# A change to a kernel

A Trainium2 kernel in raw Bass. Each change is traced through the code before it is run; then its result is given, and at the end why.

## The inputs

The reference program's inputs, by name, type and shape:

~~~text
L0_attn_a_x: float32 [8, 512, 1024]
L0_attn_a_wq_w: float32 [1024, 1024]
L0_attn_a_wq_b: float32 [1024]
L0_attn_a_wk_w: float32 [32, 1024]
L0_attn_a_wk_b: float32 [32]
L0_attn_a_wv_w: float32 [32, 1024]
L0_attn_a_wv_b: float32 [32]
L0_attn_a_wo_w: float32 [1024, 1024]
L0_attn_a_wo_b: float32 [1024]
L0_attn_b_w_down: float32 [128, 1024]
L0_attn_b_b_down: float32 [128]
L0_attn_b_w_up: float32 [1024, 128]
L0_attn_b_b_up: float32 [1024]
L0_attn_b_gate1: float32 []
L0_attn_b_hy_in_w: float32 [552, 128]
L0_attn_b_hy_conv_w: float32 [288, 1, 7]
L0_attn_b_hy_conv_b: float32 [288]
L0_attn_b_hy_dt_bias: float32 [4]
L0_attn_b_hy_A_log: float32 [4]
L0_attn_b_hy_D: float32 [4]
L0_attn_b_hy_fcD_w: float32 [4, 256]
L0_attn_b_hy_norm_w: float32 [256]
L0_attn_b_hy_out_w: float32 [128, 256]
L0_ffn_W_base: float32 [1024, 1024]
L0_ffn_b_base: float32 [1024]
L0_ffn_enc0: float32 [32, 1024]
L0_ffn_enc1: float32 [8, 1024]
L0_ffn_coefs0: float32 [3, 1024, 32]
L0_ffn_coefs1: float32 [3, 1024, 8]
L0_ffn_mask0: bool [3, 1024, 32]
L0_ffn_mask1: bool [3, 1024, 8]
~~~

## The kernel

This version passes the check below. Parts that the changes do not touch are left out, as marked.

~~~python
from contextlib import ExitStack
import concourse.bass as bass
from concourse import mybir
P = 128
EPS = 1e-5
ALU = mybir.AluOpType
ACT = mybir.ActivationFunctionType
AX = mybir.AxisListType
F32 = mybir.dt.float32
F32R = mybir.dt.float32r
BF16 = mybir.dt.bfloat16
U8 = mybir.dt.uint8
def attention_program(nc, x, wq_t, wkv_t, wo_t, bq, bkv, kv_scale, bo, ident, ident_b, causal_b, wq_split, x1):
    BATCH, T, D = x.shape
    HEAD = wkv_t.shape[1] // 4
    TILES, CH = T // P, D // P
    GROUPS, GH = D // P, P // HEAD
    HALF = 512
    KROWS = 3 * HEAD
    FIT = [min(GH, TILES // (i + 1)) for i in range(TILES)]
    IN_GROUP = [(i, range(j, j + FIT[i])) for i in range(TILES) for j in range(0, GH, FIT[i])]
# ... lines 22 to 29 stand in the diff
        i, heads = IN_GROUP[u % PER_GROUP]
        return u // PER_GROUP, i, heads, (i + 1) * P
    def finishing(s, at):
        return s // PER_GROUP - 1 if s >= PER_GROUP and s % PER_GROUP == at else None
    with ExitStack() as ctx:
        def sb(name, shape, dt=F32):
            return ctx.enter_context(nc.sbuf_tensor(name, shape, dt))
        def sem(name):
            return ctx.enter_context(nc.semaphore(name))
        wo_hi, wo_lo = sb("wo_hi", [P, CH, D], F32R), sb("wo_lo", [P, CH, D], F32R)
        wkv_hi, wkv_lo = sb("wkv_hi", [P, CH, P], F32R), sb("wkv_lo", [P, CH, P], F32R)
        wq_hi, wq_lo = sb("wq_hi", [P, CH, P], F32R), sb("wq_lo", [P, CH, P], F32R)
        x_ring = sb("x_ring", [P, 2, D])
# ... lines 43 to 55 stand in the diff
        stats, mean_var = sb("stats", [P, 2, 2, 6]), sb("mean_var", [P, 2, 2])
        var_eps, inv_std, neg_half = sb("var_eps", [P, 2]), sb("inv_std", [P, 2]), sb("neg_half", [P, 1])
        bo_rows = sb("bo_rows", [P, D])
        bq_sb, bkv_sb, kvs_sb, bkv_scaled = sb("bq_sb", [P, CH]), sb("bkv_sb", [P, 1]), sb("kvs_sb", [P, 1]), sb("bkv_scaled", [P, 1])
        ident_sb, identb_sb, causal_sb = sb("ident_sb", [P, P]), sb("identb_sb", [P, P], BF16), sb("causal_sb", [P, P], BF16)
        ps = ctx.enter_context(nc.psum_tensor("ps_attn", [P, 8, HALF], F32))
        params_in, stage_in, stage_used, staged_hi, staged_lo = (sem("params_in"), [sem("stage_in_0"), sem("stage_in_1")], sem("stage_used"),
# ... lines 63 to 69 stand in the diff
        WQ_STAGED = 1 + CH
        def stage(n):
            s = r_ring[:, n % 2, :]
            return s.rearrange("p (c m) -> p c m", c=CH) if n == 0 else s
        with nc.Block() as block:
            @block.sync
            def _(sp):
                params = [(ident_sb[:, :], ident), (identb_sb[:, :], ident_b), (causal_sb[:, :], causal_b),
                          (bo_rows[:, :], bo), (bq_sb[:, :], bq), (bkv_sb[:, :], bkv), (kvs_sb[:, :], kv_scale)]
                for dst, src in params:
                    sp.dma_start(dst, src).then_inc(params_in, DMA)
                for n, (src, _, _) in enumerate(staged):
                    if n >= 2:
                        sp.wait_ge(staged_lo, n - 1)
                    sp.dma_start(stage(n), src).then_inc(stage_in[n % 2], DMA)
                    if n == WQ_STAGED - 1:
                        sp.wait_ge(staged_lo, WQ_STAGED)
                        for c in range(CH):
                            for part, w in ((0, wo_hi), (1, wo_lo)):
                                sp.dma_start(wq_split[part, :, :, c, :].rearrange("g p m -> p g m"),
                                             w[:, c, :].bitcast(F32).rearrange("p (g m) -> p g m", g=GROUPS)).then_inc(wq_out, DMA)
                        sp.wait_ge(wq_out, 2 * CH * DMA)
# ... lines 92 to 98 stand in the diff
            @block.scalar
            def _(act):
                for n, (_, hi, _) in enumerate(staged):
                    act.wait_ge(stage_in[n % 2], DMA * (n // 2 + 1))
                    if n == WQ_STAGED:
                        act.wait_ge(wq_out, 2 * CH * DMA)
                    nc.scalar.copy(hi, stage(n)).then_inc(staged_hi, 1)
                act.wait_ge(bkv_ready, 1)
                act.wait_ge(params_in, 7 * DMA)
            @block.vector
            def _(dve):
                for n, (_, hi, lo) in enumerate(staged):
                    dve.wait_ge(staged_hi, n + 1)
                    nc.vector.tensor_tensor(lo, stage(n), hi.bitcast(F32), ALU.subtract).then_inc(staged_lo, 1)
                dve.wait_ge(setup_done, 2)
                dve.wait_ge(params_in, 7 * DMA)
            @block.tensor
            def _(pe):
                pe.wait_ge(params_in, 7 * DMA)
                pe.wait_ge(staged_lo, len(staged))
        row_sems = []
        def row_sem(name):
            row_sems.append(sem(name))
            return row_sems[-1]
        x_in, stats_done, mv_done, eps_done, std_done, xn_done = ([row_sem("x_in_0"), row_sem("x_in_1")], row_sem("stats_done"), row_sem("mv_done"),
                                                                  row_sem("eps_done"), row_sem("std_done"), row_sem("xn_done"))
# ... lines 125 to 131 stand in the diff
        pt_ready, pt_done, av_done, ohi_done, olo_done = (row_sem("pt_ready"), row_sem("pt_done"), row_sem("av_done"),
                                                          row_sem("ohi_done"), row_sem("olo_done"))
        r_in, r_bias, y_ready, y_used, x1_done, x1_out = ([row_sem("r_in_0"), row_sem("r_in_1")], row_sem("r_bias"), row_sem("y_ready"), row_sem("y_used"),
# ... lines 135 to 141 stand in the diff
                    def load_x(t):
                        if t >= 2:
# ... lines 144 to 161 stand in the diff
                        sp.dma_start(r_ring[:, t % 2, :], x[b, t * P:(t + 1) * P, :]).then_inc(r_in[t % 2], DMA)
# ... lines 163 to 183 stand in the diff
                        store(0)
                        load_r(2)
# ... lines 186 to 199 stand in the diff
                        pool.wait_ge(mv_done, t + 1)
                        nc.gpsimd.tensor_scalar(var_eps[:, t % 2:t % 2 + 1], mean_var[:, t % 2, 1:2], EPS, None,
                                                ALU.add).then_inc(eps_done, 1)
                        pool.wait_ge(eps_done, t + 1)
                        nc.gpsimd.tensor_tensor(inv_std[:, t % 2:t % 2 + 1], var_eps[:, t % 2:t % 2 + 1], neg_half[:, :],
                                                ALU.pow).then_inc(std_done, 1)
                    def widen(g):
                        pool.wait_ge(inv_done, g + 1)
                        if g:
                            pool.wait_ge(olo_done, g)
                        nc.gpsimd.tensor_copy(att[:, :].rearrange("p (i j d) -> p i j d", i=TILES, j=GH),
                                              inv_den[:, g % 2, :, :, None].to_broadcast([P, TILES, GH, HEAD])).then_inc(wide_done, 1)
                    def add_bias(t):
# ... lines 213 to 223 stand in the diff
                    if b is not None:
                        widen(GROUPS - 1)
                    if nxt is not None:
                        inv_sqrt(2)
# ... lines 228 to 242 stand in the diff
                            act.wait_ge(att_done, g)
                        nc.scalar.copy(inv_rows[:, :], ps[:, PROJ, :]).then_inc(spread_done, 1)
                    def finish_high(g):
                        act.wait_ge(att_done, g + 1)
                        nc.scalar.copy(at_hi[:, g, :], att[:, :]).then_inc(ohi_done, 1)
                    def x_high(t):
                        for h in range(2):
                            act.wait_ge(xt_ready, 2 * t + h + 1)
# ... lines 251 to 256 stand in the diff
                                act.wait_ge(inv_done, g - 1)
                            act.wait_ge(max_done, s + 1)
                            if s >= P_RING:
                                act.wait_ge(pt_ready, s - P_RING + 1)
                            for m, j in enumerate(heads):
                                exp = nc.scalar.activation(probs[:, s % P_RING, m * n:(m + 1) * n],
# ... lines 263 to 274 stand in the diff
                        finish_copy(GROUPS - 1)
                    if nxt is not None:
                        x_high(1)
                    if b is not None:
                        finish_high(GROUPS - 1)
                    if nxt is not None:
# ... lines 281 to 297 stand in the diff
                            dve.wait_ge(wide_done, g - 1)
                        nc.vector.reciprocal(inv_den[:, g % 2, :, :], den[:, g % 2, :, :]).then_inc(inv_done, 1)
                    def finish_scale(g):
                        dve.wait_ge(av_done, (g + 1) * PER_GROUP)
                        dve.wait_ge(spread_done, g + 1)
                        if g:
                            dve.wait_ge(olo_done, g)
                        nc.vector.tensor_tensor(att[:, :], ps[:, 6 + g % 2, :], inv_rows[:, :], ALU.mult).then_inc(att_done, 1)
                    def finish_low(g):
                        dve.wait_ge(ohi_done, g + 1)
                        nc.vector.tensor_tensor(at_lo[:, g, :], att[:, :], at_hi[:, g, :].bitcast(F32),
                                                ALU.subtract).then_inc(olo_done, 1)
                    def moments(t):
                        dve.wait_ge(x_in[t % 2], (t // 2 + 1) * DMA)
# ... lines 312 to 315 left out
                    def normalise(t):
                        dve.wait_ge(mv_done, t + 1)
                        dve.wait_ge(std_done, t + 1)
                        nc.vector.tensor_scalar(x_ring[:, t % 2, :], x_ring[:, t % 2, :], mean_var[:, t % 2, 0:1],
                                                inv_std[:, t % 2:t % 2 + 1], ALU.subtract, ALU.mult).then_inc(xn_done, 1)
                    def x_low(t):
                        for h in range(2):
                            dve.wait_ge(xhi_done, 2 * t + h + 1)
                            cols = (slice(None), slice(4 * h, 4 * h + 4), slice(t * P, (t + 1) * P))
                            nc.vector.tensor_tensor(xn_lo[cols], ps[:, XT0 + h, :].rearrange("p (c t) -> p c t", t=P),
                                                    xn_hi[cols].bitcast(F32), ALU.subtract).then_inc(xlo_done, 1)
                    def add_residual(t):
                        dve.wait_ge(r_bias, t + 1)
                        for h in range(2):
                            dve.wait_ge(y_ready, 2 * t + h + 1)
                            half = r_ring[:, t % 2, h * HALF:(h + 1) * HALF]
                            add = nc.vector.tensor_tensor(half, ps[:, h, :], half, ALU.add)
                            if h == 0:
                                add.then_inc(y_used, 1)
                            else:
                                add.then_inc(x1_done, 1)
                    if b is not None:
                        for s in range(UNITS + T_LAG):
                            if s < UNITS:
                                g, i, heads, n = unit(s)
                                dve.wait_ge(s_ready, s + 1)
                                nc.vector.tensor_reduce(neg_max[:, s % STAT, 0:len(heads)],
                                                        ps[:, s % S_RING, 0:n * len(heads)].rearrange("p (j k) -> p j k", k=n),
                                                        AX.X, ALU.max, negate=True).then_inc(max_done, 1)
# ... lines 345 to 355 stand in the diff
                                if (done := finishing(s, INV_AT)) is not None:
                                    finish_inverse(done)
                                if (done := finishing(s, SCALE_AT)) is not None:
# ... lines 359 to 361 left out
                                if nxt is not None and s // PER_GROUP == GROUPS - 1 and s % PER_GROUP in (3, 4, 5, 6):
                                    tile, part = divmod(s % PER_GROUP - 3, 2)
                                    (normalise if part else moments)(tile)
                        finish_inverse(GROUPS - 1)
                    elif nxt is not None:
# ... lines 367 to 369 left out
                    if nxt is not None:
                        x_low(0)
                        x_low(1)
                    if b is not None:
                        finish_scale(GROUPS - 1)
                        finish_low(GROUPS - 1)
                    if nxt is not None:
# ... lines 377 to 381 left out
                    if nxt is not None:
                        x_low(2)
                    if b is not None:
                        add_residual(1)
# ... lines 386 to 399 stand in the diff
                    if b is not None:
                        add_residual(2)
                        add_residual(3)
                @block.tensor
                def _(pe):
                    def split_product(out, a_hi, a_lo, b_hi, b_lo, first, last):
                        nc.tensor.matmul(out, a_hi, b_hi, start=first, stop=False)
                        nc.tensor.matmul(out, a_lo, b_hi, start=False, stop=False)
                        return nc.tensor.matmul(out, a_hi, b_lo, start=False, stop=last)
# ... lines 409 to 415 stand in the diff
                                mm.then_inc(q_ready, 1)
                    def finish_spread(g):
                        pe.wait_ge(wide_done, g + 1)
                        pe.wait_ge(qlo_done, min(g + 2, GROUPS - 1))
                        if g:
                            pe.wait_ge(spread_done, g)
                        for i in range(TILES):
                            mm = nc.tensor.matmul(ps[:, PROJ, i * P:(i + 1) * P], att[:, i * P:(i + 1) * P], ident_sb[:, :],
                                                  start=True, stop=True)
                        mm.then_inc(spread_ready, 1)
                    def transposes(t):
                        pe.wait_ge(xn_done, t + 1)
                        for h in range(2):
                            if t:
                                pe.wait_ge(xlo_done, 2 * (t - 1) + h + 1)
                            for c in range(4):
                                mm = nc.tensor.transpose(ps[:, XT0 + h, c * P:(c + 1) * P],
                                                         x_ring[:, t % 2, (4 * h + c) * P:(4 * h + c + 1) * P], ident_sb[:, :])
                            mm.then_inc(xt_ready, 1)
                    def output(t):
                        for h in range(2):
# ... lines 437 to 441 left out
                            for c in range(CH):
                                if t == 0 and h == 0 and c >= CH - 2:
                                    pe.wait_ge(olo_done, c + 1)
                                tok = slice(t * P, (t + 1) * P)
                                out = slice(h * HALF, (h + 1) * HALF)
                                mm = split_product(ps[:, h, :], at_hi[:, c, tok], at_lo[:, c, tok], wo_hi[:, c, out],
                                                   wo_lo[:, c, out], c == 0, c == CH - 1)
                            mm.then_inc(y_ready, 1)
                    if b is not None:
                        for s in range(UNITS + AV_LAG):
# ... lines 452 to 458 stand in the diff
                                    cols = ps[:, s % S_RING, m * n:(m + 1) * n]
                                    nc.tensor.matmul(cols, q_stack[:, g % 2, j, i * P:(i + 1) * P], k_stack[:, 0:n],
                                                     start=True, stop=False)
                                    mm = nc.tensor.matmul(cols[:, n - P:n], identb_sb[:, :], causal_sb[:, :], start=False, stop=True)
                                mm.then_inc(s_ready, 1)
                                q_unit = s % PER_GROUP
                                if q_unit < Q_UNITS and g + 1 < GROUPS:
                                    if q_unit == 0 and g:
                                        pe.wait_ge(qlo_done, g)
                                        if g >= 2:
                                            pe.wait_ge(spread_done, g - 1)
                                    q_part(g + 1, range(q_unit * CH // Q_UNITS, (q_unit + 1) * CH // Q_UNITS))
                                if (done := finishing(s, SPREAD_AT)) is not None:
                                    finish_spread(done)
                            if T_LAG <= s < UNITS + T_LAG:
                                u = s - T_LAG
                                g, i, heads, n = unit(u)
                                pe.wait_ge(exp_done, u + 1)
                                if u >= T_RING:
                                    pe.wait_ge(pt_done, u - T_RING + 1)
                                for k in range(n * len(heads) // P):
                                    mm = nc.tensor.transpose(ps[:, 4 + u % T_RING, k * P:(k + 1) * P],
                                                             probs[:, u % P_RING, k * P:(k + 1) * P], ident_sb[:, :])
                                mm.then_inc(pt_ready, 1)
                            if s >= AV_LAG:
                                u = s - AV_LAG
                                g, i, heads, n = unit(u)
                                pe.wait_ge(pt_done, u + 1)
                                if u % PER_GROUP == 0 and g >= 2:
# ... lines 488 to 497 stand in the diff
                    if b is not None:
                        finish_spread(GROUPS - 1)
                    if nxt is not None:
# ... lines 501 to 503 left out
                    if nxt is not None:
                        transposes(2)
                    if b is not None:
                        output(1)
# ... lines 508 to 525 stand in the diff
            nc.all_engine_barrier(sems_to_clear=range(row_sems[0].num, row_sems[-1].num + 1))
        row(None, 0)
        with nc.Fori(0, BATCH - 1) as b:
            row(b, b + 1)
        row(BATCH - 1, None)
def mixer_program(nc, x1, w, c, out):
    L, T, D = x1.shape
    PB = P // L
    TILES = 4
    STEPS = T // (PB * TILES)
    CH = D // P
    HALF = 512
    COLS = TILES * P
    DM = 128
    DIN, NH, DST, TAPS = 2 * DM, 4, 16, 7
    HD = DIN // NH
    C_ROW = 32
# ... lines 543 to 546 left out
    DMA = 16
    NORMS = [(1, 0), (1, 1), (2, 0), (1, 2), (2, 1), (1, 3), (2, 2), (2, 3), (3, 0), (3, 1), (3, 2), (3, 3)]
    KIND2 = [e for e, (k, _) in enumerate(NORMS) if k == 2]
    GEMMS = [e for e, (k, _) in enumerate(NORMS) if k != 2]
    Y0, XT0, DOWN, UP0 = 0, 2, 4, 5
    with ExitStack() as ctx:
        def sb(name, shape, dt=F32):
            return ctx.enter_context(nc.sbuf_tensor("m_" + name, shape, dt))
# ... lines 555 to 590 left out
        ps = ctx.enter_context(nc.psum_tensor("ps_mixer", [P, 8, HALF], F32))
        PARAMS = (len(names) + len(con) + 3) * DMA
# ... lines 593 to 599 left out
        with nc.Block() as block:
            @block.sync
            def _(sp):
                for n in names:
                    sp.dma_start(par[n][:], w[n]).then_inc(params_in, DMA)
                for n in con:
                    sp.dma_start(con[n][:], c[n]).then_inc(params_in, DMA)
                for dst, n in ((enc, "enc"), (coef, "coefs"), (mask, "masks")):
                    sp.dma_start(dst[:], w[n]).then_inc(params_in, DMA)
                for n in range(2 * CH + 1):
                    if 2 <= n < CH + 2:
                        if n - 2 < CH - 1:
                            sp.wait_ge(basis_part, n - 1)
                        else:
                            sp.wait_ge(basis_ready, 2)
                    elif n >= CH + 2:
                        sp.wait_ge(sum_done, n - CH - 1)
                    src = (c["dft_t"][n * P:(n + 1) * P, :] if n < CH else
                           w["base_t"][(n - CH) * P:(n - CH + 1) * P, :] if n < 2 * CH else w["down_t"])
                    sp.dma_start(stage(n), src).then_inc(stage_in[n % 2], DMA)
            @block.gpsimd
            def _(pool):
# ... lines 622 to 626 left out
            def _(act):
# ... lines 628 to 630 left out
                for n in range(CH + 1):
                    act.wait_ge(sum_done, n + 1)
                    if n < CH:
                        nc.scalar.copy(w_hi[:, n, :], xn[:, n % 2, :]).then_inc(whi_done, 1)
                    else:
                        nc.scalar.copy(wd_hi[:, :, :], xn[:, n % 2, :].rearrange("p (c m) -> p c m", c=CH)).then_inc(whi_done, 1)
            @block.vector
            def _(dve):
# ... lines 639 to 641 left out
                nc.vector.tensor_tensor(wsum[:, :, :], wsum3[:, :, 0, :], wsum3[:, :, 1, :], ALU.add).then_inc(wsum_step, 1)
                for n in range(2, EXPERTS):
                    dve.wait_ge(wsum_step, n)
                    nc.vector.tensor_tensor(wsum[:, :, :], wsum[:, :, :], wsum3[:, :, n, :], ALU.add).then_inc(
                        wsum_done if n == EXPERTS - 1 else wsum_step, 1)
                dve.wait_ge(gate_exp, 1)
                nc.vector.tensor_scalar(keep[:, :], alpha[:, :], 1.0, None, ALU.add).then_inc(small, 1)
# ... lines 649 to 651 left out
                nc.vector.tensor_scalar(keep[:, :], alpha[:, :], -1.0, 1.0, ALU.mult, ALU.add).then_inc(small, 1)
                nc.vector.tensor_scalar(skip[:, :], alpha[:, :], 1.0, None, ALU.add).then_inc(small, 1)
# ... lines 654 to 660 left out
                for n in range(CH + 1):
                    dve.wait_ge(stage_in[(n + CH) % 2], DMA * ((n + CH) // 2 + 1))
                    if n >= 2:
                        dve.wait_ge(wlo_done, n - 1)
                    if n < CH:
                        dve.wait_ge(delta_ready, 2 * (n + 1))
                        nc.vector.scalar_tensor_tensor(xn[:, n % 2, :].rearrange("p (h n) -> p h n", h=2),
                                                       ps[:, 2 + 2 * (n % 2):4 + 2 * (n % 2), :], SCALING,
                                                       stage(n + CH).rearrange("p (h n) -> p h n", h=2), ALU.mult, ALU.add
# ... lines 670 to 673 left out
                    if n < CH:
                        nc.vector.tensor_tensor(w_lo[:, n, :], xn[:, n % 2, :], w_hi[:, n, :].bitcast(F32),
                                                ALU.subtract).then_inc(wlo_done, 1)
                    else:
                        nc.vector.tensor_tensor(wd_lo[:, :, :], xn[:, n % 2, :].rearrange("p (c m) -> p c m", c=CH),
                                                wd_hi[:, :, :].bitcast(F32), ALU.subtract).then_inc(wlo_done, 1)
            @block.tensor
            def _(pe):
                pe.wait_ge(wsum_done, 1)
                for n in range(CH):
                    pe.wait_ge(stage_in[n % 2], DMA * (n // 2 + 1))
# ... lines 685 to 704 left out
        stats_done, mv_done, eps_done, std_done, xn_done, post_done, up_bias = (
            step_sem("stats_done"), step_sem("mv_done"), step_sem("eps_done"), step_sem("std_done"), step_sem("xn_done"),
# ... lines 707 to 726 left out
        with nc.Fori(0, STEPS) as i:
            with nc.Block(no_gpsimd_drain=True) as block:
                @block.sync
                def _(sp):
                    for t in range(TILES):
                        sp.dma_start(xs[:, t, :], x1_v[i, t]).then_inc(x_in[t], DMA)
                    for t in range(TILES):
                        sp.wait_ge(y_added, 2 * (TILES + t + 1))
                        sp.dma_start(out_v[i, t], xs[:, t, :]).then_inc(out_sent, DMA)
                    sp.wait_ge(out_sent, TILES * DMA)
                @block.gpsimd
                def _(pool):
                    def inv_sqrt(e):
                        pool.wait_ge(mv_done, e + 1)
                        s = slice(e % 2, e % 2 + 1)
                        nc.gpsimd.tensor_scalar(var_eps[:, s], mean_var[:, e % 2, 1:2], EPS, None, ALU.add).then_inc(eps_done, 1)
                        pool.wait_ge(eps_done, e + 1)
                        nc.gpsimd.tensor_tensor(inv_std[:, s], var_eps[:, s], neg_half[:, 0:1], ALU.pow).then_inc(std_done, 1)
                    def post(e):
                        kind, t = NORMS[e]
                        pool.wait_ge(xn_done, e + 1)
                        if kind == 2:
                            nc.gpsimd.tensor_tensor(xs[:, t, :], xs[:, t, :], xn[:, e % 2, :], ALU.add).then_inc(up_bias, 1)
                            pool.wait_ge(up_bias, KIND2.index(e) + 1)
                        b = par["up_b"] if kind == 2 else par["base_b"]
                        nc.gpsimd.tensor_tensor(xs[:, t, :], xs[:, t, :], b[:, :], ALU.add).then_inc(post_done, 1)
                    def softplus(q):
# ... lines 754 to 762 left out
                        then(nc.gpsimd.tensor_scalar(t, s2, 1.0 / 13, 1.0 / 11, ALU.mult, ALU.add))
                        for n in (9, 7, 5, 3, 1):
                            then(nc.gpsimd.tensor_tensor(t, t, s2, ALU.mult))
                            then(nc.gpsimd.tensor_scalar(t, t, 1.0 / n, None, ALU.add))
                        nc.gpsimd.tensor_tensor(sp_log[:, :, :], t, s, ALU.mult).then_inc(sp_done, 1)
                    def hydra_inv_std(q):
                        pool.wait_ge(sq_done, TILES * (q + 1))
                        nc.gpsimd.tensor_scalar(y_std[:, :], sum_sq[:, :], 1.0 / DIN, EPS, ALU.mult, ALU.add).then_inc(ystd_done, 1)
# ... lines 771 to 789 left out
                def _(act):
                    def x_high(e):
                        for h in range(2):
                            act.wait_ge(xt_ready, 2 * e + h + 1)
                            nc.scalar.copy(xt_hi[:, e % 2, 4 * h:4 * h + 4, :],
                                           ps[:, XT0 + h, :].rearrange("p (c t) -> p c t", t=P)).then_inc(xhi_done, 1)
                    def gelu(e):
                        t = NORMS[e][1]
                        act.wait_ge(down_ready, KIND2.index(e) + 1)
                        nc.scalar.activation(h_mid[:, t * P:(t + 1) * P], ps[:, DOWN, 0:P], ACT.Gelu,
                                             bias=par["down_b"][:, :]).then_inc(h_done, 1)
                    def hydra(q):
                        for m in range(3):
                            rows = slice(0, P if m < 2 else C_ROW + DST)
                            act.wait_ge(xbc_ready, 3 * q + m + 1)
                            nc.scalar.activation(conv[rows, m, :], ps[rows, 4 + m, :], ACT.Identity, bias=par["conv_b"][rows, m:m + 1],
                                                 scale=par["conv_w"][rows, m, TAPS - 1:TAPS]).then_inc(tap0_done, 1)
# ... lines 807 to 827 left out
                        for k in range(2):
                            act.wait_ge(yf_ready, 2 * q + k + 1)
                            nc.scalar.copy(yn_feat[:, k, :], ps[:, 4 + k, :]).then_inc(yf_done, 1)
                        if q == 0:
                            act.wait_ge(o_ready, 1)
                            nc.scalar.copy(h_next[:, :], ps[:, 6, :]).then_inc(h_new, 1)
# ... lines 834 to 845 left out
                def _(dve):
                    def norm(e):
                        kind, t = NORMS[e]
                        if kind == 1:
                            dve.wait_ge(x_in[t], DMA)
# ... lines 851 to 859 left out
                        dve.wait_ge(std_done, e + 1)
# ... lines 861 to 863 left out
                        nc.vector.tensor_scalar(xn[:, e % 2, :], xs[:, t, :], mean_var[:, e % 2, 0:1], inv_std[:, e % 2:e % 2 + 1],
                                                ALU.subtract, ALU.mult).then_inc(xn_done, 1)
                    def x_low(e):
                        for h in range(2):
                            dve.wait_ge(xhi_done, 2 * e + h + 1)
                            part = (slice(None), e % 2, slice(4 * h, 4 * h + 4), slice(None))
                            nc.vector.tensor_tensor(xt_lo[part], ps[:, XT0 + h, :].rearrange("p (c t) -> p c t", t=P),
                                                    xt_hi[part].bitcast(F32), ALU.subtract).then_inc(xlo_done, 1)
                    def add(e):
                        t, g = NORMS[e][1], GEMMS.index(e)
                        dve.wait_ge(post_done, e + 1)
                        for h in range(2):
                            dve.wait_ge(y_ready, 2 * g + h + 1)
                            half = xs[:, t, h * HALF:(h + 1) * HALF]
                            nc.vector.tensor_tensor(half, ps[:, Y0 + h, :], half, ALU.add).then_inc(y_added, 1)
# ... lines 879 to 884 left out
                    def hydra(q):
# ... lines 886 to 892 left out
                        for j in range(1, TAPS):
                            for m in range(3):
# ... lines 895 to 898 left out
                                rows = slice(0, P if m < 2 else C_ROW + DST)
# ... lines 900 to 1011 left out
                def _(pe):
# ... lines 1013 to 1021 left out
                    def split_product(out, a_hi, a_lo, b_hi, b_lo, first, last):
                        nc.tensor.matmul(out, a_hi, b_hi, start=first, stop=False)
                        nc.tensor.matmul(out, a_lo, b_hi, start=False, stop=False)
                        return nc.tensor.matmul(out, a_hi, b_lo, start=False, stop=last)
                    def gemm(e):
                        g, s = GEMMS.index(e), e % 2
                        pe.wait_ge(xlo_done, 2 * (e + 1))
                        for h in range(2):
                            if g:
                                pe.wait_ge(y_added, 2 * (g - 1) + h + 1)
                            cols = slice(h * HALF, (h + 1) * HALF)
# ... lines 1033 to 1051 left out
                    def hydra(q):
# ... lines 1053 to 1083 left out
                        for t in range(TILES):
                            cols = slice(t * P, (t + 1) * P)
# ... lines 1086 to 1100 left out
                        for t in range(TILES):
# ... lines 1102 to 1104 left out
                            for n in range(NH):
                                cols = slice(n * HD, (n + 1) * HD)
# ... lines 1107 to 1156 left out
def kernel(**inputs):
# ... lines 1158 to 1164 left out
    att = {n[len("L0_attn_a_"):]: v for n, v in a.items() if n.startswith("L0_attn_a_")}
# ... lines 1166 to 1168 left out
    L, T, D = x.shape
# ... lines 1170 to 1173 left out
    DST = (hyd["hy_in_w"].shape[0] - 2 * DIN - 2 * NH) // 2
    TAPS = hyd["hy_conv_w"].shape[2]
    C_ROW = 32
    def rows(v, n=P):
# ... lines 1178 to 1230 left out
    at, mx, cn = declare(attn, "in_a_"), declare(mix, "in_m_"), declare(consts, "in_c_")
    out = nc.dram_tensor("out_0", x.shape, F32, kind="ExternalOutput").ap()
    wq_split = nc.dram_tensor("wq_split", (2, D // P, P, D // P, P), F32).ap()
    x1 = nc.dram_tensor("x1", x.shape, F32).ap()
# ... lines 1235 to 1239 left out
~~~

## The check

Each version is built for the chip and then run in the instruction-level simulator with its race detector on. The run must end, and the outputs must be finite and agree with the reference within bounds. A version can fail by a data race, a semaphore race, a deadlock, NaN or inf, wrong values, a read of memory that it has not written, or a refusal by the build. The simulator fills memory that was never written with NaN and refuses most reads of bytes that still belong to an earlier tile. The race detector takes semaphore waits and drains, with what follows from them, as order. Queue order serves between TensorE's matmuls and transposes, except in the row-tile case below; on another engine it does not order a compute instruction's write after an earlier compute instruction's read, whatever the distance. It also counts as data races, when nothing orders them, two engines on one PSUM bank and 32-partition quadrant, reads included; two matmuls from different row tiles of one tiling mode into one bank and quadrant; and two Pool instructions in which different Q7 cores both read or both write the same 16 partitions, the cores being counted from each operand's start partition. A wait on an engine's compute instruction covers its earlier compute instructions. Most reads of SBUF or PSUM bytes last written under another tensor's name are refused, padding included.

## Change 1, to the kernel above

~~~diff
--- before.py
+++ after.py
@@ -22,8 +22,9 @@
     PER_GROUP = len(IN_GROUP)
     UNITS = GROUPS * PER_GROUP
     S_RING, P_RING, T_RING, STAT = 3, 3, 2, 8
+    V_HI, V_LO = 3 * HEAD, 7 * HEAD
     T_LAG, AV_LAG = 2, 3
-    PROJ, XT0 = 3, 4
+    KV, PROJ, XT0 = 2, 3, 4
     Q_UNITS = 4
     INV_AT, SPREAD_AT, COPY_AT, SCALE_AT, HIGH_AT, LOW_AT = 2, 6, 7, 8, 8, 9
     def unit(u):
@@ -43,13 +44,11 @@
         r_ring = sb("r_ring", [P, 2, D])
         xn_hi, xn_lo = sb("xn_hi", [P, CH, T], F32R), sb("xn_lo", [P, CH, T], F32R)
         at_hi, at_lo = sb("at_hi", [P, CH, T], F32R), sb("at_lo", [P, CH, T], F32R)
-        q_hi, q_lo = sb("q_hi", [P, T], F32R), sb("q_lo", [P, T], F32R)
         q_stack = sb("q_stack", [KROWS, 2, GH, T], F32R)
         k_stack = sb("k_stack", [KROWS, T], F32R)
-        kv = sb("kv", [P, T])
-        v_pad = sb("v_pad", [P, TILES, 7 * HEAD])
+        v_pad = sb("v_pad", [P, TILES, 11 * HEAD], F32R)
         probs = sb("probs", [P, P_RING, T])
-        probs_t = sb("probs_t", [P, T_RING, T])
+        pt_hi, pt_lo = sb("pt_hi", [P, T_RING, T], F32R), sb("pt_lo", [P, T_RING, T], F32R)
         neg_max = sb("neg_max", [P, STAT, GH])
         den, inv_den = sb("den", [P, 2, TILES, GH]), sb("inv_den", [P, 2, TILES, GH])
         inv_rows, att = sb("inv_rows", [P, T]), sb("att", [P, T])
@@ -63,7 +62,6 @@
                                                                  sem("staged_hi"), sem("staged_lo"))
         wq_out, setup_done, bkv_ready = sem("wq_out"), sem("setup_done"), sem("bkv_ready")
         DMA = 16
-        STACK_DMAS = 3 * GH
         staged = [(wkv_t.rearrange("(c p) m -> p c m", p=P), wkv_hi[:, :, :], wkv_lo[:, :, :])]
         for w in (wq_t, wo_t):
             staged += [(w[c * P:(c + 1) * P, :], wo_hi[:, c, :], wo_lo[:, c, :]) for c in range(CH)]
@@ -92,7 +90,7 @@
             @block.gpsimd
             def _(pool):
                 nc.gpsimd.memset(neg_half[:, :], -0.5).then_inc(setup_done, 1)
-                nc.gpsimd.memset(v_pad[:, :, :], 0.0).then_inc(setup_done, 1)
+                nc.gpsimd.memset(v_pad[:, :, :].bitcast(F32), 0.0).then_inc(setup_done, 1)
                 pool.wait_ge(params_in, 7 * DMA)
                 nc.gpsimd.tensor_tensor(bkv_scaled[:, :], bkv_sb[:, :], kvs_sb[:, :], ALU.mult).then_inc(bkv_ready, 1)
                 pool.wait_ge(setup_done, 2)
@@ -125,7 +123,9 @@
         xt_ready, xhi_done, xlo_done = row_sem("xt_ready"), row_sem("xhi_done"), row_sem("xlo_done")
         kv_ready, kv_done, khi_done, k_done, vt_ready, v_done = (row_sem("kv_ready"), row_sem("kv_done"), row_sem("khi_done"),
                                                                  row_sem("k_done"), row_sem("vt_ready"), row_sem("v_done"))
-        wq_in, q_ready, qhi_done, qlo_done, qs_in = row_sem("wq_in"), row_sem("q_ready"), row_sem("qhi_done"), row_sem("qlo_done"), row_sem("qs_in")
+        vhi_done, pthi_done = row_sem("vhi_done"), row_sem("pthi_done")
+        wq_in, q_ready, qhi_done, qlo_done, qre_done = (row_sem("wq_in"), row_sem("q_ready"), row_sem("qhi_done"), row_sem("qlo_done"),
+                                                        row_sem("qre_done"))
         s_ready, max_done, exp_done, inv_done, wide_done, spread_ready, spread_done, att_done = (
             row_sem("s_ready"), row_sem("max_done"), row_sem("exp_done"), row_sem("inv_done"), row_sem("wide_done"), row_sem("spread_ready"),
             row_sem("spread_done"), row_sem("att_done"))
@@ -135,7 +135,9 @@
                                                           row_sem("x1_done"), [row_sem("x1_out_0"), row_sem("x1_out_1")])
         def row(b, nxt):
             def q_count(g):
-                return g if b is not None else 1
+                return g if b is not None else g - GROUPS + 1
+            def wq_count(g):
+                return g - 1 if b is not None else g - GROUPS + 1
             with nc.Block(no_gpsimd_drain=True) as block:
                 @block.sync
                 def _(sp):
@@ -144,18 +146,10 @@
                             sp.wait_ge(xt_ready, 2 * (t - 1))
                         sp.dma_start(x_ring[:, t % 2, :], x[nxt, t * P:(t + 1) * P, :]).then_inc(x_in[t % 2], DMA)
                     def load_wq(g):
+                        if b is not None or g > GROUPS:
+                            sp.wait_ge(q_ready, q_count(g - 1))
                         for part, w in ((0, wq_hi), (1, wq_lo)):
                             sp.dma_start(w[:, :, :].bitcast(F32), wq_split[part, g % GROUPS]).then_inc(wq_in, DMA)
-                    def stack(g):
-                        sp.wait_ge(qhi_done, q_count(g))
-                        if 2 <= g < GROUPS:
-                            sp.wait_ge(s_ready, (g - 1) * PER_GROUP)
-                        sp.wait_ge(qlo_done, q_count(g))
-                        for j in range(GH):
-                            rows = slice(j * HEAD, (j + 1) * HEAD)
-                            for place, src in ((0, q_hi), (1, q_lo), (2, q_hi)):
-                                sp.dma_start(q_stack[place * HEAD:(place + 1) * HEAD, g % 2, j, :].bitcast(F32),
-                                             src[rows, :].bitcast(F32)).then_inc(qs_in, DMA)
                     def load_r(t):
                         if t >= 2:
                             sp.wait_ge(x1_out[t % 2], (t // 2) * DMA)
@@ -163,21 +157,16 @@
                     def store(t):
                         sp.wait_ge(x1_done, t + 1)
                         sp.dma_start(x1[b, t * P:(t + 1) * P, :], r_ring[:, t % 2, :]).then_inc(x1_out[t % 2], DMA)
-                    if b is not None:
-                        load_wq(1)
                     if nxt is not None:
                         load_x(0)
                         load_x(1)
                     if b is not None:
                         load_r(0)
                         load_r(1)
-                        for g in range(1, GROUPS):
-                            stack(g)
-                            if g + 1 < GROUPS or nxt is not None:
-                                load_wq(g + 1)
-                    else:
-                        load_wq(0)
-                    if nxt is not None:
+                        for g in range(2, GROUPS):
+                            load_wq(g)
+                    if nxt is not None:
+                        load_wq(GROUPS)
                         load_x(2)
                         load_x(3)
                     if b is not None:
@@ -186,14 +175,14 @@
                         store(1)
                         load_r(3)
                     if nxt is not None:
-                        stack(GROUPS)
+                        load_wq(GROUPS + 1)
                     if b is not None:
                         store(2)
                         store(3)
                         for n in range(2):
                             sp.wait_ge(x1_out[n], TILES // 2 * DMA)
                     if nxt is not None:
-                        sp.wait_ge(qs_in, q_count(GROUPS) * STACK_DMAS * DMA)
+                        sp.wait_ge(wq_in, wq_count(GROUPS + 1) * 2 * DMA)
                 @block.gpsimd
                 def _(pool):
                     def inv_sqrt(t):
@@ -213,11 +202,19 @@
                         pool.wait_ge(r_in[t % 2], (t // 2 + 1) * DMA)
                         nc.gpsimd.tensor_tensor(r_ring[:, t % 2, :], r_ring[:, t % 2, :], bo_rows[:, :],
                                                 ALU.add).then_inc(r_bias, 1)
+                    def q_repeat(g, last_done, count):
+                        pool.wait_ge(last_done, count)
+                        pool.wait_ge(qhi_done, q_count(g))
+                        nc.gpsimd.tensor_copy(q_stack[2 * HEAD:3 * HEAD, g % 2, :, :], q_stack[0:HEAD, g % 2, :, :]).then_inc(qre_done, 1)
+                        pool.wait_ge(qre_done, q_count(g))
                     if b is not None:
                         add_bias(0)
                         add_bias(1)
+                        q_repeat(1, r_bias, 2)
                         for g in range(GROUPS - 1):
                             widen(g)
+                            if g + 2 < GROUPS:
+                                q_repeat(g + 2, wide_done, g + 1)
                     if nxt is not None:
                         inv_sqrt(0)
                         inv_sqrt(1)
@@ -228,15 +225,21 @@
                         inv_sqrt(3)
                     if b is not None:
                         add_bias(2)
+                    if nxt is not None:
+                        q_repeat(GROUPS, *((r_bias, 3) if b is not None else (std_done, TILES)))
+                    if b is not None:
                         add_bias(3)
                 @block.scalar
                 def _(act):
                     def q_high(g):
                         act.wait_ge(q_ready, q_count(g))
-                        if q_count(g) > 1:
-                            act.wait_ge(qs_in, (q_count(g) - 1) * STACK_DMAS * DMA)
-                        nc.scalar.activation(q_hi[:, :], ps[:, PROJ, :], ACT.Identity,
-                                             bias=bq_sb[:, g % GROUPS:g % GROUPS + 1]).then_inc(qhi_done, 1)
+                        if 2 <= g < GROUPS:
+                            act.wait_ge(s_ready, (g - 1) * PER_GROUP)
+                        for j in range(GH):
+                            rows = slice(j * HEAD, (j + 1) * HEAD)
+                            high = nc.scalar.activation(q_stack[0:HEAD, g % 2, j, :], ps[rows, PROJ, :], ACT.Identity,
+                                                        bias=bq_sb[rows, g % GROUPS:g % GROUPS + 1])
+                        high.then_inc(qhi_done, 1)
                     def finish_copy(g):
                         act.wait_ge(spread_ready, g + 1)
                         if g:
@@ -251,6 +254,13 @@
                             nc.scalar.copy(xn_hi[:, 4 * h:4 * h + 4, t * P:(t + 1) * P],
                                            ps[:, XT0 + h, :].rearrange("p (c t) -> p c t", t=P)).then_inc(xhi_done, 1)
                     if b is not None:
+                        def pt_high(u):
+                            _, _, heads, n = unit(u)
+                            act.wait_ge(pt_ready, u + 1)
+                            if u >= T_RING:
+                                act.wait_ge(av_done, u - T_RING + 1)
+                            cols = slice(0, n * len(heads))
+                            nc.scalar.copy(pt_hi[:, u % T_RING, cols], ps[:, 4 + u % T_RING, cols]).then_inc(pthi_done, 1)
                         for s in range(UNITS):
                             g, i, heads, n = unit(s)
                             if s % PER_GROUP == 0 and g >= 2:
@@ -263,12 +273,16 @@
                                                            ps[:, s % S_RING, m * n:(m + 1) * n], ACT.Exp,
                                                            bias=neg_max[:, s % STAT, m:m + 1], accum_out=den[:, g % 2, i, j:j + 1])
                             exp.then_inc(exp_done, 1)
+                            if s >= T_LAG:
+                                pt_high(s - T_LAG)
                             if s % PER_GROUP == Q_UNITS and g + 1 < GROUPS:
                                 q_high(g + 1)
                             if (done := finishing(s, COPY_AT)) is not None:
                                 finish_copy(done)
                             if (done := finishing(s, HIGH_AT)) is not None:
                                 finish_high(done)
+                        for u in range(UNITS - T_LAG, UNITS):
+                            pt_high(u)
                     if nxt is not None:
                         x_high(0)
                     if b is not None:
@@ -281,17 +295,21 @@
                         x_high(2)
                         x_high(3)
                         act.wait_ge(kv_ready, 1)
-                        nc.scalar.activation(kv[:, :], ps[:, PROJ, :], ACT.Identity, bias=bkv_scaled[:, :],
+                        if b is not None:
+                            act.wait_ge(olo_done, GROUPS)
+                        nc.scalar.activation(att[:, :], ps[:, KV, :], ACT.Identity, bias=bkv_scaled[:, :],
                                              scale=kvs_sb[:, :]).then_inc(kv_done, 1)
                         q_high(GROUPS)
                 @block.vector
                 def _(dve):
                     def q_low(g):
                         dve.wait_ge(qhi_done, q_count(g))
-                        if q_count(g) > 1:
-                            dve.wait_ge(qs_in, (q_count(g) - 1) * STACK_DMAS * DMA)
-                        nc.vector.scalar_tensor_tensor(q_lo[:, :], ps[:, PROJ, :], bq_sb[:, g % GROUPS:g % GROUPS + 1],
-                                                       q_hi[:, :].bitcast(F32), ALU.add, ALU.subtract).then_inc(qlo_done, 1)
+                        for j in range(GH):
+                            rows = slice(j * HEAD, (j + 1) * HEAD)
+                            low = nc.vector.scalar_tensor_tensor(q_stack[HEAD:2 * HEAD, g % 2, j, :], ps[rows, PROJ, :],
+                                                                 bq_sb[rows, g % GROUPS:g % GROUPS + 1],
+                                                                 q_stack[0:HEAD, g % 2, j, :].bitcast(F32), ALU.add, ALU.subtract)
+                        low.then_inc(qlo_done, 1)
                     def finish_inverse(g):
                         dve.wait_ge(exp_done, (g + 1) * PER_GROUP)
                         if g >= 2:
@@ -345,11 +363,10 @@
                             if s >= T_LAG:
                                 u = s - T_LAG
                                 _, _, heads, n = unit(u)
-                                dve.wait_ge(pt_ready, u + 1)
-                                if u >= T_RING:
-                                    dve.wait_ge(av_done, u - T_RING + 1)
-                                nc.vector.tensor_copy(probs_t[:, u % T_RING, 0:n * len(heads)],
-                                                      ps[:, 4 + u % T_RING, 0:n * len(heads)]).then_inc(pt_done, 1)
+                                dve.wait_ge(pthi_done, u + 1)
+                                cols = slice(0, n * len(heads))
+                                nc.vector.tensor_tensor(pt_lo[:, u % T_RING, cols], ps[:, 4 + u % T_RING, cols],
+                                                        pt_hi[:, u % T_RING, cols].bitcast(F32), ALU.subtract).then_inc(pt_done, 1)
                             if s < UNITS:
                                 if s % PER_GROUP == Q_UNITS and s // PER_GROUP + 1 < GROUPS:
                                     q_low(s // PER_GROUP + 1)
@@ -386,14 +403,17 @@
                     if nxt is not None:
                         x_low(3)
                         dve.wait_ge(kv_done, 1)
-                        nc.vector.tensor_copy(k_stack[:, :], kv[0:KROWS, :]).then_inc(khi_done, 1)
+                        nc.vector.tensor_copy(k_stack[:, :], att[0:KROWS, :]).then_inc(khi_done, 1)
                         dve.wait_ge(khi_done, 1)
                         low = slice(2 * HEAD, 3 * HEAD)
-                        nc.vector.tensor_tensor(k_stack[low, :], kv[low, :], k_stack[low, :].bitcast(F32),
+                        nc.vector.tensor_tensor(k_stack[low, :], att[low, :], k_stack[low, :].bitcast(F32),
                                                 ALU.subtract).then_inc(k_done, 1)
                         dve.wait_ge(vt_ready, 1)
-                        nc.vector.tensor_copy(v_pad[:, :, 3 * HEAD:4 * HEAD],
-                                              ps[:, 2, 0:TILES * HEAD].rearrange("p (k d) -> p k d", d=HEAD)).then_inc(v_done, 1)
+                        v_ps = ps[:, KV, 0:TILES * HEAD].rearrange("p (k d) -> p k d", d=HEAD)
+                        nc.vector.tensor_copy(v_pad[:, :, V_HI:V_HI + HEAD], v_ps).then_inc(vhi_done, 1)
+                        dve.wait_ge(vhi_done, 1)
+                        nc.vector.tensor_tensor(v_pad[:, :, V_LO:V_LO + HEAD], v_ps, v_pad[:, :, V_HI:V_HI + HEAD].bitcast(F32),
+                                                ALU.subtract).then_inc(v_done, 1)
                         q_low(GROUPS)
                         dve.wait_ge(k_done, 1)
                         dve.wait_ge(v_done, 1)
@@ -409,7 +429,8 @@
                     def q_part(g, chunks):
                         for c in chunks:
                             if c == 0:
-                                pe.wait_ge(wq_in, q_count(g) * 2 * DMA)
+                                if wq_count(g):
+                                    pe.wait_ge(wq_in, wq_count(g) * 2 * DMA)
                             mm = split_product(ps[:, PROJ, :], wq_hi[:, c, :], wq_lo[:, c, :], xn_hi[:, c, :], xn_lo[:, c, :],
                                                c == 0, c == CH - 1)
                             if c == CH - 1:
@@ -452,7 +473,8 @@
                             if s < UNITS:
                                 g, i, heads, n = unit(s)
                                 if s % PER_GROUP == 0 and g:
-                                    pe.wait_ge(qs_in, g * STACK_DMAS * DMA)
+                                    pe.wait_ge(qlo_done, g)
+                                    pe.wait_ge(qre_done, g)
                                 if s >= S_RING:
                                     pe.wait_ge(exp_done, s - S_RING + 1)
                                 for m, j in enumerate(heads):
@@ -488,10 +510,11 @@
                                     pe.wait_ge(att_done, g - 1)
                                 for m, j in enumerate(heads):
                                     for k in range(i + 1):
-                                        lead = (GH - 1 - j) * HEAD
-                                        mm = nc.tensor.matmul(ps[:, 6 + g % 2, i * P:(i + 1) * P], v_pad[:, k, lead:lead + P],
-                                                              probs_t[:, u % T_RING, m * n + k * P:m * n + (k + 1) * P],
-                                                              start=(j == 0 and k == 0), stop=(j == GH - 1 and k == i))
+                                        high, low = (slice(v - j * HEAD, v - j * HEAD + P) for v in (V_HI, V_LO))
+                                        cols = slice(m * n + k * P, m * n + (k + 1) * P)
+                                        mm = split_product(ps[:, 6 + g % 2, i * P:(i + 1) * P], v_pad[:, k, high], v_pad[:, k, low],
+                                                           pt_hi[:, u % T_RING, cols], pt_lo[:, u % T_RING, cols],
+                                                           j == 0 and k == 0, j == GH - 1 and k == i)
                                 mm.then_inc(av_done, 1)
                     if nxt is not None:
                         transposes(0)
@@ -508,18 +531,18 @@
                     if nxt is not None:
                         transposes(3)
                         pe.wait_ge(xlo_done, 2 * TILES)
+                        for c in range(CH):
+                            mm = split_product(ps[:, KV, :], wkv_hi[:, c, :], wkv_lo[:, c, :], xn_hi[:, c, :], xn_lo[:, c, :],
+                                               c == 0, c == CH - 1)
+                        mm.then_inc(kv_ready, 1)
                         if b is not None:
                             pe.wait_ge(spread_done, GROUPS)
-                        for c in range(CH):
-                            mm = split_product(ps[:, PROJ, :], wkv_hi[:, c, :], wkv_lo[:, c, :], xn_hi[:, c, :], xn_lo[:, c, :],
-                                               c == 0, c == CH - 1)
-                        mm.then_inc(kv_ready, 1)
+                        q_part(GROUPS, range(CH))
                         pe.wait_ge(kv_done, 1)
                         for k in range(TILES):
-                            mm = nc.tensor.transpose(ps[:, 2, k * HEAD:(k + 1) * HEAD], kv[3 * HEAD:4 * HEAD, k * P:(k + 1) * P],
+                            mm = nc.tensor.transpose(ps[:, KV, k * HEAD:(k + 1) * HEAD], att[3 * HEAD:4 * HEAD, k * P:(k + 1) * P],
                                                      ident_sb[3 * HEAD:4 * HEAD, 3 * HEAD:4 * HEAD])
                         mm.then_inc(vt_ready, 1)
-                        q_part(GROUPS, range(CH))
                     if b is not None:
                         output(2)
                         output(3)
~~~

### Trace

1. The hunks, in order.
   - Constants: `V_HI, V_LO = 3 * HEAD, 7 * HEAD`, and `KV = 2` names a PSUM bank.
   - Buffers: `q_hi`, `q_lo`, `kv` and `probs_t` go. `v_pad` widens to `11 * HEAD` in F32R, and `pt_hi`, `pt_lo` arrive.
   - `STACK_DMAS` goes; the `v_pad` memset gains a bitcast.
   - Semaphores: `vhi_done`, `pthi_done`, `qre_done` arrive; `qs_in` goes.
   - `q_count` changes, `wq_count` is new. On sync, `stack` goes and `load_wq` waits on `q_ready`.
   - Pool: `q_repeat` fills the third block of `q_stack`.
   - ACT: `q_high` writes `q_stack` per head, `pt_high` is new, and the KV projection lands in `att`.
   - DVE: `q_low` runs per head; `pt_lo`, the V split and `k_stack` from `att` follow.
   - PE: new waits for q, a split AV product, KV in bank 2, and `q_part(GROUPS)` moved before the V transposes.

2. Numbers. `wkv_hi` is `[P, CH, P]`, so HEAD = 32 and GH = 4. With halves of 512, D = 1024, CH = 8, GROUPS = 8; T = 512 and TILES = 4. FIT = [4, 2, 1, 1], PER_GROUP = 1+2+4+4 = 11, UNITS = 88. Per partition: `q_hi`, `q_lo`, `kv` free 6 KiB; `v_pad` adds 2 KiB and the pt pair adds 4 KiB. Net growth is 0.

3. Does the padded V window mix high and low? V_HI = 96, V_LO = 224, width 352. For j = 0 high is 96:224 and low is 224:352; for j = 3 they are 0:128 and 128:256. High windows end at or before 224 and low windows start at or after 128, past V_HI's 96:128. The value sits at row 32j of each. The memset zeroes the rest under the same name. Closed.

4. Are the `wq_in` counts right? Row with b and nxt: loads g = 2..7, then 8 and 9, at 32 each. `q_part(1)` has `wq_count` 0 and no wait; group 1 (9 % 8) was loaded by the preceding row, which ends on `sp.wait_ge(wq_in, wq_count(GROUPS + 1) * 2 * DMA)`. `q_part(4)` waits 96, the loads 2, 3, 4. `q_part(8)` waits 7 × 32, and load 9 is issued only after `q_ready` 8. Row None: `wq_count(8)` = 1, `wq_count(9)` = 2, with two loads. Load g+1 waits for `q_ready` of g, itself behind load g's count, so later increments cannot meet an earlier wait. Closed.

5. Can sync or Pool deadlock? `load_wq(8)` waits `q_ready` 7, reached in group 6. `load_wq(9)` follows `store(1)`, and `store(1)` needs only `output(1)`, which precedes `q_part(8)` on PE. On Pool, `q_repeat(2)` follows `widen(0)`, whose inverse comes at s = 13; `qhi_done` 2 comes at s = 15; PE needs `qre_done` 2 at s = 22. The last, `q_repeat(GROUPS)`, waits `r_bias` 3 and `qhi_done` 8, neither of which depends on `add_bias(3)`. In row None it waits `std_done` 4, which four `inv_sqrt` calls reach. Closed.

6. May a q slot be overwritten while PE reads it? `q_high(g)` for 2 ≤ g < 8 has `act.wait_ge(s_ready, (g - 1) * PER_GROUP)`, covering group g-2, the slot's last reader. For g = 8 the exps already stand behind every score through `max_done`. `q_low` and `q_repeat` stand behind `qhi_done`. PE reads after `qlo_done` g and `qre_done` g. In `q_repeat`, Q7 cores 0 and 1 write partitions 64..95, which other Pool work gives to cores 4 and 5; the waits before and after it separate the neighbours. Closed.

7. Does the probability pipeline hold at a middle step s? ACT runs exp(s), then pt_high(s-2), which needs PE transposes at step s and AV(s-4) from step s-1. DVE pt_lo(s-2) waits `pthi_done` s-1. PE transposes(s-2) wait `pt_done` s-3, from the preceding DVE steps. The two bank reads, ACT then DVE, are ordered by `pthi_done`. `pt_lo` is overwritten behind the ACT wait on `av_done`. The tail pt_high(86), (87) matches DVE steps 88, 89. Closed.

8. KV in bank 2 and `att`. The last score unit in bank 2 is 86; its exp and max precede `xlo_done` 8 on their own engines. ACT writes `att` after `olo_done` 8, past `finish_high` and `finish_low`. The V transposes wait `kv_done`, and DVE reads the bank after `vt_ready`. `q_part(8)` uses bank 3 after `spread_done` 8. Closed.

9. Operand legality of the per-head instructions. The ACT form `activation(q_stack[0:HEAD, ...], ps[rows, PROJ, :], ..., bias=bq_sb[rows, ...])` has its tensor input in PSUM and one SBUF pointer. Pool's copy has one input. Neither is a two-SBUF-input DVE case.

10. The DVE form is `scalar_tensor_tensor(q_stack[HEAD:2 * HEAD, ...], ps[rows, PROJ, :], bq_sb[rows, ...], q_stack[0:HEAD, ...].bitcast(F32), ALU.add, ALU.subtract)`, with `rows = slice(j * HEAD, (j + 1) * HEAD)`. Its SBUF inputs are the pointer scalar `bq_sb[rows]` and the tensor `q_stack[0:HEAD]`. Do their start partitions agree? j = 0: 0 and 0. j = 1: 32 and 0. j = 2: 64 and 0. j = 3: 96 and 0. The Trainium skill (VectorE: DVE Perf Modes) states that the compiler back end compares the start partitions of the SBUF inputs, pointer scalar included, of `scalar_tensor_tensor`, and refuses with NCC_IBIR297 when they differ. The exemption for a pointer scalar in PSUM does not apply, because `bq_sb` comes from `sb(...)`. The removed form used `bq_sb` and `q_hi` on all partitions, both starting at 0. Three of every four new instructions break the rule.

11. Other two-input DVE operations: the V split and `pt_lo` have one input in PSUM; `k_stack[low]` and `att[low]` both start at 64. Neither is caught.

12. Weighing. Orders, counts and banks close in steps 3 to 8. The one fault is the differing SBUF starts in `q_low`, present in the instruction as built and independent of any schedule. It is met before any simulation, so the forecast is a refusal by the build. The remaining doubt is whether this build applies that back-end check.

Verdict before the run: the build refuses it (chance of passing: 14 in 100).

### Result

The version passed the check.

## Why change 1 passed

A near version failed with a data race:

~~~text
RaceCondition: Serialization hazard (Pool instruction with Q7 core 4 writing SBUF partitions 64-79 then Pool instruction with Q7 core 0 writing SBUF partitions 64-79): the earlier instruction is Pool instruction #20 and engine Pool is only synchronized with Pool instructions through #18 when the current instruction issues; two Q7 cores both reading, or both writing, the same 16 SBUF partitions at the same time can corrupt data and hang the Pool engine (seen on trn2 hardware). Make the Pool engine wait for the earlier instruction's completion before it issues the current one.
Earlier instruction:
[cut]
~~~

From that version to this one:

~~~diff
--- before.py
+++ after.py
@@ -203,15 +203,17 @@
                         nc.gpsimd.tensor_tensor(r_ring[:, t % 2, :], r_ring[:, t % 2, :], bo_rows[:, :],
                                                 ALU.add).then_inc(r_bias, 1)
-                    def q_repeat(g):
+                    def q_repeat(g, last_done, count):
+                        pool.wait_ge(last_done, count)
                         pool.wait_ge(qhi_done, q_count(g))
                         nc.gpsimd.tensor_copy(q_stack[2 * HEAD:3 * HEAD, g % 2, :, :], q_stack[0:HEAD, g % 2, :, :]).then_inc(qre_done, 1)
+                        pool.wait_ge(qre_done, q_count(g))
                     if b is not None:
                         add_bias(0)
                         add_bias(1)
-                        q_repeat(1)
+                        q_repeat(1, r_bias, 2)
                         for g in range(GROUPS - 1):
                             widen(g)
                             if g + 2 < GROUPS:
-                                q_repeat(g + 2)
+                                q_repeat(g + 2, wide_done, g + 1)
                     if nxt is not None:
                         inv_sqrt(0)
@@ -225,5 +227,5 @@
                         add_bias(2)
                     if nxt is not None:
-                        q_repeat(GROUPS)
+                        q_repeat(GROUPS, *((r_bias, 3) if b is not None else (std_done, TILES)))
                     if b is not None:
                         add_bias(3)
~~~

The place that could most easily break is the new Pool copy in `q_repeat`. It reads `q_stack[0:HEAD, ...]` and writes `q_stack[2 * HEAD:3 * HEAD, ...]`. The message counts cores from the operand's start, so core 0 writes partitions 64-79. In a full-height Pool instruction such as `widen` or `add_bias`, core 4 writes those partitions.

The deciding rule comes from the message and the check: two Q7 cores may not both write the same 16 partitions without a wait. The GPSIMD page agrees that consecutive Pool instructions are no barrier between cores.

`pool.wait_ge(last_done, count)` closes the side before the copy: `r_bias` 2 after two `add_bias` calls, `wide_done` g + 1 after `widen(g)`, `r_bias` 3 before the last copy, or `std_done` `TILES` in the first row. `pool.wait_ge(qre_done, q_count(g))` closes the side after it.

The near version had only the `qhi_done` wait, which is on ACT. Its message names a core 4 write, then a core 0 write, with Pool synchronized only through #18 while #20 was outstanding. That is the side before the copy; #20 is likely a full-height Pool instruction such as `add_bias`. The side after the copy, without its wait, was not run alone.

On a chip. No chip run of this version is shown, and a pass in the simulator leaves that open.

The trace in hindsight. Step 10 went wrong. It quoted `bq_sb[rows, g % GROUPS:g % GROUPS + 1]` beside `q_stack[0:HEAD, g % 2, j, :]`, found starts 32, 64 and 96 against 0, and took NCC_IBIR297 as a refusal in this check. The VectorE page does say that the compiler back end refuses such a `scalar_tensor_tensor`; the build accepted it here, so the build in this check did not refuse on that rule.

The same page's hang rule was not applied: `is_A` needs two SBUF tensor inputs, and here one tensor input is in PSUM and one of the two SBUF operands is a pointer scalar. It would have shown that only the back-end check was at stake, a doubt that step 12 named and then set at 14.

Step 6 reached the Pool risk and the waits around the copy, with cores 0 and 1 against 4 and 5, but did not name which instruction each wait covers. Step 2 does not name the removed `probs_t`, but its 4 KiB for the pt pair is already net of it: the pair takes 8 KiB, `probs_t` gave back 4 KiB, and the net growth of 0 stands.

To carry over. When a Pool copy is added whose operands start at a nonzero partition, count its Q7 cores from each operand's start and look for a completion wait on both sides against full-height Pool neighbours.
